# A change to a kernel

A Trainium2 kernel in Tile. Each change is traced through the code before it is run; then its result is given, and at the end why.

## The inputs

The reference program's inputs, by name, type and shape:

~~~text
x: float32 [64, 1024, 14, 14]
L0_conv_w1: float32 [256, 1024, 1, 1]
L0_conv_b1: float32 [256]
L0_conv_g1: float32 [256]
L0_conv_be1: float32 [256]
L0_conv_w2: float32 [256, 256, 3, 3]
L0_conv_b2: float32 [256]
L0_conv_g2: float32 [256]
L0_conv_be2: float32 [256]
L0_conv_w3: float32 [1024, 256, 1, 1]
L0_conv_b3: float32 [1024]
L0_conv_g3: float32 [1024]
L0_conv_be3: float32 [1024]
L0_conv_residual_scale: float32 [1]
L1_conv_w1: float32 [256, 1024, 1, 1]
L1_conv_b1: float32 [256]
L1_conv_g1: float32 [256]
L1_conv_be1: float32 [256]
L1_conv_w2: float32 [256, 256, 3, 3]
L1_conv_b2: float32 [256]
L1_conv_g2: float32 [256]
L1_conv_be2: float32 [256]
L1_conv_w3: float32 [1024, 256, 1, 1]
L1_conv_b3: float32 [1024]
L1_conv_g3: float32 [1024]
L1_conv_be3: float32 [1024]
L1_conv_residual_scale: float32 [1]
~~~

## The kernel

This version passes the check below. Parts that the changes do not touch are left out, as marked.

~~~python
import itertools
from contextlib import ExitStack
from functools import partial
import concourse.bass as bass
import concourse.tile as tile
from concourse import masks, mybir
from concourse._compat import with_exitstack
FP = mybir.dt.float32
AF = mybir.ActivationFunctionType
ALU = mybir.AluOpType
P = 128
N, C, H, W = 64, 1024, 14, 14
HW = H * W
M = 256
CS = C // P
MS = M // P
G = 2
T = N // G
PX = G * HW
WH = W // 2
EPS = 1e-5
NPX = N * HW
CH = 2
NT = NPX // (CH * P)
NZT = 4
LAG = 14
GI = 8
NG = N // GI
GPX = GI * HW
RT, NF, NK = 4, 6, 5
LINE = GI * W
BUFS = dict(u=3, t=3, r=4, sums=4, ms=3, f=2)
D0, D1D2, D3, D1, D2 = range(NK)
B1, G1, BE1, B2, G2, BE2 = (MS * i for i in range(6))
B3, G3, BE3 = (6 * MS + CS * i for i in range(3))
RS = 6 * MS + 3 * CS
NPAR = RS + 1
NROW = M
@with_exitstack
def bottlenecks(ctx: ExitStack, tc: tile.TileContext, x, w1s, w2s, w3s, pars, out):
    nc = tc.nc
    keep = ctx.enter_context(tc.tile_pool(name="keep", bufs=1))
    small = ctx.enter_context(tc.tile_pool(name="small", bufs=2))
    dram = ctx.enter_context(tc.tile_pool(name="dram", bufs=1, space=bass.MemoryType.DRAM))
    y_all = keep.tile([P, MS, NPX], FP, tag="y", name="y")
    y_grp = y_all.rearrange("p s (g h l) -> p s g h l", g=NG, h=H)
    mids = [dram.tile([P, CS * PX], FP, tag=f"mid{t}", name=f"mid{t}") for t in range(T)]
    us = [
        [dram.tile([P, MS, MS, NK, P], FP, tag=f"u{b}_{i}", name=f"u{b}_{i}") for i in range(NF)] for b in range(2)
    ]
    def two(t, s):
        j = t % (GI // G)
        return y_grp[:, s, t // (GI // G), :, j * G * W : (j + 1) * G * W]
    class Psum:
        def __init__(self, scope, cycle, **bufs):
            self.pool = scope.enter_context(tc.tile_pool(name="psum", bufs=1, space=bass.MemoryType.PSUM))
            self.cycle, self.bufs = itertools.cycle(cycle), bufs
        def tile(self, n=PX, tag=None):
            tag = tag or next(self.cycle)
            return self.pool.tile([P, 512], FP, tag=tag, name=tag, bufs=self.bufs.get(tag, 1))[:, :n]
    def load_x(pool, b, t, parts=1):
        xt = pool.tile([P, CS, PX], FP, tag="x", name=f"x_{b}_{t}")
        n = CS // parts
        for i in range(parts):
            nc.sync.dma_start(
                out=xt[:, i * n : (i + 1) * n, :].rearrange("p s f -> p (s f)"),
                in_=(x[t] if b == 0 else mids[t])[:, i * n * PX : (i + 1) * n * PX],
            )
        return xt
    def load_w1(pool, b):
        w = pool.tile([P, MS, 2, CS // 2, P], FP, tag="w1", name=f"w1_{b}")
        for h in range(2):
            for o in range(MS):
                nc.scalar.dma_start(out=w[:, o, h], in_=w1s[b][:, o, h])
        return w
    def combine(pool, name, a):
        s = [pool.tile(a[0][0].shape, FP, tag=f"{name}s{i}", name=f"{name}s{i}") for i in range(4)]
        tc.keep_in_program_order(nc.vector.tensor_add(s[0], a[1][0], a[1][1]))
        nc.vector.tensor_sub(s[1], s[0], a[0][0])
        tc.keep_in_program_order(nc.vector.tensor_sub(s[2], a[0][0], a[1][0]))
        nc.vector.tensor_sub(s[3], a[0][1], s[1])
        return a, s
    def combine_w1(pool, w):
        return combine(pool, "w1", [[w[:, o, h] for h in range(2)] for o in range(MS)])
    def combine_w3(pool, w):
        n = CS // 2
        return combine(pool, "w3", [[w[:, s, o * n : (o + 1) * n] for s in range(MS)] for o in range(2)])
    def load_w3(pool, b):
        w = pool.tile([P, MS, CS, P], FP, tag="w3", name=f"w3_{b}")
        nc.sync.dma_start(out=w, in_=w3s[b])
        return w
    def matmul(*args, **kw):
        tc.keep_in_program_order(nc.tensor.matmul(*args, **kw))
    def filters(b, s, o, spare):
        first, second = spare
        w = 3 * P
        g = first[:, : 3 * w].rearrange("p (r m) -> p r m", r=3)
        even, quad = first[:, 3 * w : 4 * w], first[:, 4 * w : 5 * w]
        nc.sync.dma_start(out=g, in_=w2s[b][:, s, o])
        tc.keep_in_program_order(nc.vector.tensor_add(even, g[:, 0], g[:, 2]))
        nc.scalar.activation(even, even, AF.Copy, scale=-1.0 / 6)
        tc.keep_in_program_order(
            nc.vector.scalar_tensor_tensor(quad, g[:, 2], 4.0, g[:, 0], ALU.mult, ALU.add)
        )
        nc.scalar.activation(quad, quad, AF.Copy, scale=1.0 / 24)
        n = NK * P
        for i in range(NF):
            u = second[:, (i - 1) * n : i * n] if 0 < i < NF - 1 else first[:, 3 * w :][:, (2 * w if i == 0 else 0) :]
            u = u[:, :n].rearrange("p (k m) -> p k m", k=NK)
            r = u[:, 0:3, :].rearrange("p k m -> p (k m)")
            if i in (0, NF - 1):
                nc.scalar.activation(r, g[:, 0 if i == 0 else 2], AF.Copy, scale=0.25 if i == 0 else 1.0)
            else:
                base, by = ((even, -1.0 / 6), (even, 1.0 / 6), (quad, 1.0 / 12), (quad, -1.0 / 12))[i - 1]
                nc.vector.scalar_tensor_tensor(r, g[:, 1], by, base, ALU.mult, ALU.add)
            nc.vector.tensor_sub(
                u[:, D1 : D2 + 1], u[:, D0 : D3 + 1 : D3 - D0], u[:, D1D2 : D1D2 + 1].to_broadcast([P, 2, P])
            )
            nc.gpsimd.dma_start(out=us[b][i][:, s, o], in_=u)
    class Seven:
        def bank(self, tag):
            return self.psum.tile(self.n, self.prefix + tag)
        def p1(self):
            self.y = self.bank("y")
            yield from self.product(self.y, self.a[0][0], self.b[0][0], True)
            self.after1()
        def p2(self):
            self.x = self.bank("x")
            yield from self.product(self.x, self.a[0][1], self.b[1][0], True)
            self.after2()
        def p3(self):
            yield from self.product(self.p, self.s[3], self.b[1][1], False)
            self.after3()
        def p4(self):
            yield from self.product(self.y, self.a[1][1], self.t4, False)
            self.after4()
        def p5(self):
            self.p = self.bank("p")
            yield from self.product(self.p, self.s[0], self.t1, True)
            self.after5()
        def p6(self):
            yield from self.product(self.y, self.s[1], self.t2, False)
            self.after6()
        def p7(self):
            yield from self.product(self.y, self.s[2], self.t3, False)
            self.after7()
    def stream(items):
        before = None
# ... lines 149 to 163 left out
    def act(*args, **kw):
        tc.keep_in_program_order(nc.scalar.activation(*args, **kw))
    class Conv1(Seven):
        prefix = "a"
        def __init__(self, psum, pool, xs, ts, w1, par, stats):
            self.psum, self.pool, self.ts, self.par, self.stats = psum, pool, ts, par, stats
            self.a, self.s = w1
            self.n = n = len(xs) * PX // 2
            px = [slice(0, n)] * 2 if len(xs) == 2 else [slice(0, n), slice(n, 2 * n)]
            self.b = [
                [xt[:, h * CS // 2 : (h + 1) * CS // 2, p] for xt, p in zip((xs[0], xs[-1]), px)] for h in range(2)
            ]
        def sum(self, i):
            return self.pool.tile([P, CS // 2, self.n], FP, tag=f"at{i}", name=f"at{i}")
        def product(self, bank, w, b, start):
            n = CS // 2
            for i in range(n):
                matmul(bank, w[:, i, :], b[:, i, :], start=start and i == 0, stop=i == n - 1, skip_group_check=True)
                yield
        def saved(self, tag):
            v = self.pool.tile([P, self.n], FP, tag=tag, name=tag)
            act(v, self.y, AF.Copy)
            return v
        def end(self):
            if self.ts[-1] == T - 1 - len(self.ts):
                summarize(self.stats, T // 2 - 1, T - len(self.ts), PX)
        def result(self, o, i, bank, more=None):
            bias = self.par[:, B1 + o : B1 + o + 1]
            if len(self.ts) == 2:
# ... lines 193 to 203 left out
        def after1(self):
            self.u1 = self.saved("au1")
            self.t1, self.t2, self.t3 = (self.sum(i) for i in range(1, 4))
            nc.vector.tensor_sub(self.t3, self.b[1][1], self.b[0][1])
            nc.vector.tensor_add(self.t2, self.t3, self.b[0][0])
            nc.vector.tensor_sub(self.t1, self.b[0][1], self.b[0][0])
        def after2(self):
            self.result(0, 0, self.x, self.u1)
        def after3(self):
            self.result(0, 1, self.p, self.u2)
        def after4(self):
            self.result(1, 0, self.y)
        def after5(self):
            pass
        def after6(self):
            self.u2 = self.saved("au2")
            self.t4 = self.sum(4)
            nc.vector.tensor_sub(self.t4, self.b[1][0], self.t2)
        def after7(self):
            self.result(1, 1, self.p, self.saved("au3"))
    class Conv3(Seven):
        prefix = "c"
        def __init__(self, psum, pool, xt, q, ys, sums, w3, aff, to):
            self.psum, self.pool, self.xt, self.n = psum, pool, xt, PX // 2
            self.o, self.to = (q, q + CS // 2), to
            (a, s), (self.scale, self.shift) = w3, aff
            self.a, self.s = [[w[:, q] for w in row] for row in a], [w[:, q] for w in s]
            self.b, (self.t1, self.t2, self.t3, self.t4) = ys, sums
            self.u12 = pool.tile([P, PX], FP, tag="cu12", name="cu12", bufs=2)
        def product(self, bank, w, b, start):
            matmul(
                bank.rearrange("p (h l) -> p h l", l=G * W), w, b, start=start, stop=True, skip_group_check=True
            )
            yield
        def saved(self, v, row):
            o = self.o[row]
            act(v, self.y, AF.Identity, scale=self.scale[:, o : o + 1])
            return v
        def part(self, row, i):
            return self.xt[:, self.o[row], i * self.n : (i + 1) * self.n]
        def add(self, row, i, bank):
            o, v = self.o[row], self.part(row, i)
            nc.vector.scalar_tensor_tensor(v, bank, self.scale[:, o : o + 1], v, ALU.mult, ALU.add)
        def relu(self, row):
            o = self.o[row]
            v = self.xt[:, o, :]
            act(v, v, AF.Relu, bias=self.shift[:, o : o + 1])
        def after1(self):
            self.saved(self.u12[:, : self.n], 0)
        def after6(self):
            self.saved(self.u12[:, self.n :], 0)
        def after2(self):
            self.add(0, 0, self.x)
        def after5(self):
            self.add(1, 1, self.p)
        def after7(self):
            u3 = self.saved(self.pool.tile([P, self.n], FP, tag="cu3", name="cu3", bufs=2), 1)
            nc.gpsimd.tensor_add(self.part(1, 1), self.part(1, 1), u3)
        def after3(self):
            self.add(0, 1, self.p)
            v = self.xt[:, self.o[0], :]
            nc.gpsimd.tensor_add(v, v, self.u12)
        def after4(self):
            self.add(1, 0, self.y)
        def end(self):
            for row in range(2):
                self.relu(row)
            if self.to is not None:
                nc.scalar.dma_start(out=self.to, in_=self.xt.rearrange("p s f -> p (s f)"))
    def plain_conv1(psum, t, xt, a, par, stats):
        banks = [psum.tile() for o in range(MS)]
        for h in range(2):
            for o, ps in enumerate(banks):
                for s in range(CS // 2):
                    matmul(ps, a[o][h][:, s], xt[:, h * CS // 2 + s], start=h + s == 0, stop=h + s == CS // 2)
        for o, ps in enumerate(banks):
            y = two(t, o)
            nc.scalar.activation(
                y, ps.rearrange("p (h l) -> p h l", h=H), AF.Identity, bias=par[:, B1 + o : B1 + o + 1]
            )
            nc.vector.bn_stats(stats[:, o, t, :], y)
    def norm(s, y, aff):
        scale, shift = aff
        nc.scalar.activation(y, y, AF.Relu, bias=shift[:, s : s + 1], scale=scale[:, s : s + 1])
    def norm_vector(s, y, aff):
        scale, shift = aff
        nc.vector.tensor_scalar(y, y, scale[:, s : s + 1], shift[:, s : s + 1], ALU.mult, ALU.add)
        nc.vector.tensor_scalar(y, y, 0.0, None, ALU.max)
    def conv2(psum, pool, b, par, aff, stats):
        pairs = [(g, p) for g in range(NG) for p in ((1, 2), (3, 4), (0, NF - 1))]
        def rows(g, s, k, first, end):
            return y_grp[:, s, g, 4 * first + k - 1 : 4 * end + k - 4 : 4, :]
        def new(tag):
            return pool.tile([P, MS, RT, LINE], FP, tag=tag, name=tag, bufs=BUFS.get(tag, 1))
        def last(to, g, k, by, s=slice(0, MS)):
            nc.scalar.activation(to[:, s, RT - 1, :], y_grp[:, s, g, 4 * (RT - 1) + k - 1, :], AF.Copy, scale=by)
        def stt(to, a, by, c):
            nc.vector.scalar_tensor_tensor(to, a, by, c, ALU.mult, ALU.add)
        def combine(g, pair, between=None):
            full = RT - 1
            ra, rb = new("r"), new("r")
            made = []
            def ready(r):
                i = pair[len(made)]
                lines = (full if i == NF - 1 else RT) * GI
                r = r.rearrange("p s r (i w) -> p s (r i) w", i=GI)[:, :, :lines]
                sums = pool.tile([P, MS, RT * GI, WH], FP, tag="sums", name="sums", bufs=BUFS["sums"])[:, :, :lines]
                nc.vector.tensor_add(sums, r[:, :, :, WH:], r[:, :, :, :WH])
                u = pool.tile([P, MS, MS, NK, P], FP, tag="u", name="u", bufs=BUFS["u"])
                nc.sync.dma_start(out=u, in_=us[b][i])
                made.append((i, lines, r, sums, u))
            both = slice(0, MS)
            if pair[0] == 1:
                t1, t2 = new("t"), new("t")
                slots = [both] if between is None else [slice(s, s + 1) for s in range(MS)]
                for part in slots:
                    if part.start:
                        between()
                    last(t1, g, 2, -4.0, part)
                    last(t2, g, 1, -4.0, part)
                    for s in range(part.start, part.stop):
                        stt(t1[:, s, :full], rows(g, s, 2, 0, full), -4.0, rows(g, s, 4, 0, full))
                        stt(t2[:, s, :full], rows(g, s, 1, 0, full), -4.0, rows(g, s, 3, 0, full))
                    nc.vector.tensor_add(ra[:, part], t1[:, part], t2[:, part])
                ready(ra)
                nc.vector.tensor_sub(rb, t1, t2)
                ready(rb)
            elif pair[0] == 3:
                t3, t4 = new("t"), new("t")
                last(t3, g, 2, -1.0)
                last(t4, g, 1, -1.0)
                for t, k in ((t3, 4), (t4, 3)):
                    ins = nc.vector.tensor_sub(
                        t[:, :, :full], rows(g, both, k, 0, full), rows(g, both, k - 2, 0, full)
                    )
                    if g == 0:
                        tc.keep_in_program_order(ins)
                stt(ra, t4, 2.0, t3)
                ready(ra)
                stt(rb, t4, -2.0, t3)
                ready(rb)
            else:
                last(ra, g, 2, -5.0)
                for s in range(MS):
                    stt(ra[:, s, :full], rows(g, s, 2, 0, full), -5.0, rows(g, s, 4, 0, full))
                    stt(rb[:, s, :full], rows(g, s, 3, 0, full), -5.0, rows(g, s, 5, 0, full))
                for s in range(MS):
                    stt(ra[:, s, 1:], rows(g, s, 0, 1, RT), 4.0, ra[:, s, 1:])
                    stt(rb[:, s, :full], rows(g, s, 1, 0, full), 4.0, rb[:, s, :full])
                ready(ra)
                ready(rb)
            return made
        def products(made, first):
            done = []
            for i, lines, r, sums, u in made:
                n = lines * WH
                m = psum.tile(2 * RT * GI * WH).rearrange("p (o n) -> p o n", o=MS)
                eos = [psum.tile(2 * RT * GI * WH).rearrange("p (q n) -> p q n", q=2) for o in range(MS)]
                def shared(o, s):
                    nc.tensor.matmul(
                        m[:, o, :n], u[:, s, o, D1D2], sums[:, s].rearrange("p l c -> p (l c)"),
                        start=(s == 0), stop=(s == MS - 1),
                    )
                def columns(o, s, part):
                    odd, even = (eos[o][:, q, :n].rearrange("p (l c) -> p l c", c=WH) for q in range(2))
                    to, k, v = (
                        (odd, D1, r[:, s, :, WH:]),
                        (odd[:, :, : WH - 1], D3, r[:, s, :, WH + 1 :]),
                        (even, D2, r[:, s, :, :WH]),
                        (even[:, :, 1:], D0, r[:, s, :, : WH - 1]),
                    )[part]
                    start = s == 0 and part % 2 == 0
                    stop = s == MS - 1 and part % 2 == 1
                    if by_slot:
                        start, stop = s + part == 0, s == MS - 1 and part == 3
                    nc.tensor.matmul(to, u[:, s, o, k], v, start=start, stop=stop, skip_group_check=by_slot)
                by_slot = first and not done
                if by_slot:
                    order = [(s, o, part) for s in range(MS) for o in range(MS) for part in range(4)]
                    order += [(s, o, None) for o in range(MS) for s in range(MS)]
                else:
                    order = [
                        (s, o, part) for o in range(MS) for part in (None, 0, 1, 2, 3) for s in range(MS)
                    ]
                for s, o, part in order:
                    if part is None:
                        shared(o, s)
                    else:
                        columns(o, s, part)
                ms = pool.tile([P, MS, RT * GI * WH], FP, tag="ms", name="ms", bufs=BUFS["ms"])
                if i == 1:
                    for o in range(MS):
                        nc.scalar.activation(
                            ms[:, o, :n], m[:, o, :n], AF.Identity, bias=par[:, B2 + o : B2 + o + 1]
                        )
                else:
                    nc.scalar.activation(ms[:, :, :n], m[:, :, :n], AF.Copy)
                done.append((n, lines, ms, eos))
            return done
        def column(item, f, o):
            n, lines, ms, eos = item
            nc.vector.tensor_tensor(
                f[:, o].rearrange("p r (i q c) -> p q (r i) c", i=GI, q=2)[:, :, :lines],
                eos[o][:, :, :n].rearrange("p q (l c) -> p q l c", c=WH),
                ms[:, o, None, :n].to_broadcast([P, 2, n]).rearrange("p q (l c) -> p q l c", c=WH),
                ALU.add,
            )
        def finish(g, pair, done, acc):
            fa, fb = new("f"), new("f")
            out_rows = [y_grp[:, :, g, k::4, :] for k in range(4)]
            full = RT - 1
            def stat(o, k):
                nc.vector.bn_stats(stats[:, o, 4 * g + k, :], out_rows[k][:, o])
            if pair[0] in (1, 3):
                for item, f in zip(done, (fa, fb)):
                    for o in range(MS):
                        column(item, f, o)
            if pair[0] == 1:
                acc = new("fa"), new("fb")
                nc.vector.tensor_add(acc[0], fa, fb)
                nc.vector.tensor_sub(acc[1], fa, fb)
            elif pair[0] == 3:
                a, d = acc
                c, e = new("fc"), new("fd")
                nc.vector.tensor_add(c, fa, fb)
                nc.vector.tensor_sub(e, fa, fb)
                for o in range(MS):
                    stt(out_rows[1][:, o], e[:, o], 2.0, d[:, o])
                    stt(out_rows[2][:, o], c[:, o, :full], 4.0, a[:, o, :full])
                nc.vector.tensor_add(a, a, c)
                stt(d[:, :, :full], e[:, :, :full], 8.0, d[:, :, :full])
                for o in range(MS):
                    stat(o, 1)
                    stat(o, 2)
            else:
                for item, f, more, k in zip(done, (fa, fb), acc, (0, 3)):
                    n = RT if k == 0 else full
                    for o in range(MS):
                        column(item, f, o)
                        nc.vector.tensor_add(out_rows[k][:, o], more[:, o, :n], f[:, o, :n])
                        stat(o, k)
                if g == NG - 2:
                    summarize(stats, 4 * (NG // 2), 4 * (NG - 1), GPX // 4)
            return acc
        half = 8
        norm(0, y_grp[:, 0, 0], aff)
        norm_vector(1, y_grp[:, 1, 0, :half], aff)
        ahead = combine(*pairs[0], lambda: norm(1, y_grp[:, 1, 0, half:], aff))
        acc = None
        for k, (g, pair) in enumerate(pairs):
            if pair[0] == 1 and g + 1 < NG:
                for s in range(MS):
                    norm(s, y_grp[:, s, g + 1], aff)
            now, ahead = ahead, combine(*pairs[k + 1]) if k + 1 < len(pairs) else None
            acc = finish(g, pair, products(now, k == 0), acc)
    def conv3(psum, t, o, w3):
        ps = psum.tile()
        for s in range(MS):
            matmul(
                ps.rearrange("p (h l) -> p h l", h=H), w3[:, s, o, :], two(t, s), start=(s == 0), stop=(s == MS - 1)
            )
        return ps
    def gram(psum, pool, aff, crow, beside):
        g0, g1 = psum.tile(M + 1, "cp"), psum.tile(P + 1, "ap")
        zts = [pool.tile([P, CH, M + 1], FP, tag=f"zt{i}", name=f"zt{i}") for i in range(NZT)]
# ... lines 469 to 471 left out
        def products(k, zt):
            for c in range(CH):
                first, last = k == 0 and c == 0, k == NT - 1 and c == CH - 1
                nc.tensor.matmul(g0, zt[:, c, 0:P], zt[:, c, :], start=first, stop=last)
                nc.tensor.matmul(g1, zt[:, c, P:M], zt[:, c, P:], start=first, stop=last)
        before = None
        for k in range(NT):
# ... lines 479 to 486 left out
            tp = psum.tile(CH * M)
# ... lines 488 to 503 left out
    def conv3_stats(psum, one, pool, grams, w3, ccol, mv):
        g0p, g1p = grams
        g0 = one.tile([P, M + 1], FP, tag="g0", name="g0")
        g1 = one.tile([P, P + 1], FP, tag="g1", name="g1")
        off = one.tile([P, P], FP, tag="goff", name="goff")
        nc.vector.tensor_scalar(g0, g0p, 1.0 / NPX, None, ALU.mult)
        nc.scalar.activation(g1, g1p, AF.Copy, scale=1.0 / NPX)
        nc.vector.tensor_scalar(off, g0[:, P:M], 2.0, None, ALU.mult)
        m = one.tile([P, MS, 2], FP, tag="zmean", name="zmean")
# ... lines 513 to 515 left out
        quad = psum.tile(3 * CS, "ax").rearrange("p (o k) -> p o k", k=3)
        ones = one.tile([P, 1], FP, tag="ones", name="ones")
        nc.vector.memset(ones, 1.0)
        half = CS // 2
        q = pool.tile([P, MS, C], FP, tag="x", name="q")
        for h in range(2):
            cols = slice(h * half, (h + 1) * half)
            t0, t1 = psum.tile(half * P), psum.tile(half * P)
# ... lines 524 to 535 left out
        r = small.tile([P, CS, 3], FP, tag="quad", name="quad")
        nc.vector.tensor_copy(r, quad)
        nc.vector.tensor_copy(mv[:, :, 0], r[:, :, 0])
        sq = small.tile([P, CS], FP, tag="sq", name="sq")
        nc.vector.tensor_mul(sq, r[:, :, 1], r[:, :, 1])
        nc.vector.tensor_sub(mv[:, :, 1], r[:, :, 2], sq)
    def residual(psum, pool, b, t, w3, aff, made=()):
        scale, shift = aff
        xt = load_x(pool, b, t)
        to = mids[t] if b == 0 else out[t]
# ... lines 546 to 558 left out
    def fused(psum, pool, xpool, first, w1, w3, aff, par, stats):
        xs = [first, load_x(xpool, 0, 1)]
        def last_convs():
            for t in range(1, T):
# ... lines 563 to 566 left out
                for i in range(4):
                    v = pool.tile([P, PX // 2], FP, tag=f"ct{i}", name=f"ct{i}", bufs=2 if i > 1 else 1)
# ... lines 569 to 576 left out
        def first_convs():
            for t in range(T):
                yield Conv1(psum, pool, xs[t : t + 1], (t,), w1, par, stats)
# ... lines 580 to 586 left out
    def stats_tile(n, name):
        return keep.tile([P, n, T, nc.vector.BN_STATS_DIM], FP, tag=f"stats{n}", name=name)
    def summarize(stats, half, end, count):
        n = stats.shape[1]
        mv = small.tile([P, n, 2, nc.vector.BN_AGGR_DIM], FP, tag=f"part{n}", name="part")
        bounds = 0, half, end
        for o in range(n):
            for h in range(2):
                nc.vector.bn_aggr(
                    mv[:, o, h, :], stats[:, o, bounds[h] : bounds[h + 1], :].rearrange("p t f -> p (t f)")
                )
        for h in range(2):
            to, c = stats[:, :, end - 1, 3 * h : 3 * h + 3], float(count * (bounds[h + 1] - bounds[h]))
            nc.vector.memset(to[:, :, 0:1], c)
            nc.vector.tensor_copy(to[:, :, 1:2], mv[:, :, h, 0:1])
            nc.vector.tensor_scalar(to[:, :, 2:3], mv[:, :, h, 1:2], c, None, ALU.mult)
    def aggregate(stats, first):
        n = stats.shape[1]
        mv = small.tile([P, n, nc.vector.BN_AGGR_DIM], FP, tag=f"mv{n}", name="mv")
        for o in range(n):
            nc.vector.bn_aggr(mv[:, o, :], stats[:, o, first:, :].rearrange("p t f -> p (t f)"))
        return mv
    def affine(mv, n, par, g, be, conv_bias=None):
        def tl(name):
            return small.tile([P, n], FP, tag=f"{name}{n}", name=name)
        v, sd, r, q = tl("v"), tl("sd"), tl("r"), tl("q")
        nc.scalar.activation(sd, mv[:, :, 1], AF.Sqrt, bias=eps)
        nc.vector.tensor_scalar(v, mv[:, :, 1], EPS, None, ALU.add)
        nc.vector.reciprocal(r, sd)
        nc.vector.tensor_mul(q, r, v)
        nc.vector.scalar_tensor_tensor(q, q, -0.5, r, ALU.mult, ALU.mult)
        nc.vector.scalar_tensor_tensor(r, q, 1.5, r, ALU.add, ALU.mult)
        scale, shift = tl("scale"), tl("shift")
        nc.vector.tensor_mul(scale, r, par[:, g : g + n])
        if conv_bias is None:
            off = mv[:, :, 0]
        else:
            off = tl("off")
            bias = par[:, conv_bias : conv_bias + n]
            nc.vector.tensor_add(off, mv[:, :, 0], bias)
            nc.vector.tensor_sub(off, off, bias)
        nc.vector.scalar_tensor_tensor(shift, off, -1.0, scale, ALU.mult, ALU.mult)
        nc.vector.tensor_add(shift, shift, par[:, be : be + n])
        return scale, shift
    def softplus(par):
        a = par[:, RS : RS + 1]
        def tl(name):
            return small.tile([P, 1], FP, tag=name, name=name)
# ... lines 635 to 651 left out
    ident = keep.tile([P, P], FP, tag="ident", name="ident")
    eps = keep.tile([P, 1], FP, tag="eps", name="eps")
# ... lines 654 to 656 left out
    with tc.tile_pool(name="first", bufs=1) as one, tc.tile_pool(
        name="first_x", bufs=4
    ) as xpool, ExitStack() as scope:
        psum = Psum(scope, ["ps"], ps=4, ay=2)
        w1 = load_w1(one, 0)
        pair = [load_x(xpool, 0, t, 4 if t == 0 else 2) for t in range(2)]
        for b in range(2):
            p = keep.tile([P, NPAR], FP, tag=f"par{b}", name=f"par{b}")
# ... lines 665 to 670 left out
        def items():
            for t in range(2, T, 2):
                xs = [load_x(xpool, 0, t + i) for i in range(2)]
                yield Conv1(psum, one, xs, (t, t + 1), w1, par[0], stats1)
                if t % 4 == 2 and t // 4 < MS * MS:
                    piece = t // 4
                    spare = y_all[:, piece % MS, NPX // 2 :].rearrange("p (i f) -> i p f", i=2)
                    filters(0, piece // MS, piece % MS, spare)
        for _ in stream(items()):
            pass
    for b in range(2):
        pb = par[b]
        sp = softplus(pb)
        ccol = keep.tile([P, MS], FP, tag="ccol", name="ccol")
        nc.vector.tensor_scalar(ccol, pb[:, BE2 : BE2 + MS], 0.0, None, ALU.max)
        aff = affine(aggregate(stats1, T - 3 + b), MS, pb, G1, BE1)
        stats2 = stats_tile(MS, f"stats2_{b}")
        with tc.tile_pool(name=f"conv2_{b}", bufs=1) as pool, ExitStack() as scope:
            conv2(Psum(scope, ["ps"], ps=8), pool, b, pb, aff, stats2)
        with tc.tile_pool(name=f"last_{b}", bufs=1) as one, tc.tile_pool(
            name=f"last_x_{b}", bufs=4 if b == 0 else 5
        ) as xpool:
            w3 = load_w3(one, b)
            if b == 0:
                w1 = load_w1(one, b + 1)
            aff = affine(aggregate(stats2, 4 * (NG - 1) - 1), MS, pb, G2, BE2)
            with ExitStack() as scope:
                if b == 0:
                    psum = Psum(scope, ["cy", "ay", "cx", "cy", "ay"], cy=2, ay=2)
                else:
                    psum = Psum(scope, ["ps"], ps=5)
                with tc.tile_pool(name=f"gram_{b}", bufs=1) as pool:
                    crow = pool.tile([P, M], FP, tag="crow", name="crow")
                    nc.sync.dma_start(out=crow, in_=pars[b][:, NPAR:])
                    tc.keep_in_program_order(nc.vector.tensor_scalar(crow, crow, 0.0, None, ALU.max))
                    def piece(s, o):
                        spare = [xpool.tile([P, CS * PX], FP, tag="x", name="spare") for i in range(2)]
                        filters(1, s, o, spare)
# ... lines 709 to 715 left out
                    mv3 = small.tile([P, CS, nc.vector.BN_AGGR_DIM], FP, tag="mv3", name="mv3")
# ... lines 717 to 726 left out
                with tc.tile_pool(name=f"conv1_{b + 1}", bufs=1) as pool:
                    fused(psum, pool, xpool, first, *weights, aff, par[b + 1], stats1)
def kernel(**inputs):
# ... lines 730 to 732 left out
    def packed(b):
        def get(name):
            return np.asarray(inputs[f"L{b}_conv_{name}"])
        cols = [get(n).reshape(P, MS) for n in ("b1", "g1", "be1", "b2", "g2", "be2")]
# ... lines 737 to 749 left out
    aps = {
        k: nc.dram_tensor(k, v.shape, mybir.dt.from_np(v.dtype), kind="ExternalInput").ap()
        for k, v in arrays.items()
    }
    out = nc.dram_tensor("out", (T, P, CS * PX), FP, kind="ExternalOutput").ap()
# ... lines 755 to 762 left out
~~~

## The check

Each version is built for the chip and then run in the instruction-level simulator with its race detector on. The run must end, and the outputs must be finite and agree with the reference within bounds. A version can fail by a data race, a semaphore race, a deadlock, NaN or inf, wrong values, a read of memory that it has not written, or a refusal by the build. The simulator fills memory that was never written with NaN and refuses most reads of bytes that still belong to an earlier tile. Tile gives a tile its slot at its first write; tiles of one tag take their slots in the order in which the code first writes them, while other ready work may be reordered; a deadlock over slots is found when the kernel is built.

## Change 1, to the kernel above

~~~diff
--- before.py
+++ after.py
@@ -27,10 +27,15 @@
 GI = 8
 NG = N // GI
 GPX = GI * HW
-RT, NF, NK = 4, 6, 5
+RT, NF = 4, 6
 LINE = GI * W
-BUFS = dict(u=3, t=3, r=4, sums=4, ms=3, f=2)
-D0, D1D2, D3, D1, D2 = range(NK)
+BUFS = dict(u=3, t=3, r=4, sums=4, diffs=2, v=2, ms=3, f=2)
+PARTS = 5
+FOUR = 3, 4, 5
+NKS = [4 if i in FOUR else 5 for i in range(NF)]
+NK = max(NKS)
+D0, D1D2, D3, D1, D2 = range(5)
+D0M2, SUM, DIFF, D3M1 = range(4)
 B1, G1, BE1, B2, G2, BE2 = (MS * i for i in range(6))
 B3, G3, BE3 = (6 * MS + CS * i for i in range(3))
 RS = 6 * MS + 3 * CS
@@ -46,7 +51,8 @@
     y_grp = y_all.rearrange("p s (g h l) -> p s g h l", g=NG, h=H)
     mids = [dram.tile([P, CS * PX], FP, tag=f"mid{t}", name=f"mid{t}") for t in range(T)]
     us = [
-        [dram.tile([P, MS, MS, NK, P], FP, tag=f"u{b}_{i}", name=f"u{b}_{i}") for i in range(NF)] for b in range(2)
+        [dram.tile([P, MS, MS, NKS[i], P], FP, tag=f"u{b}_{i}", name=f"u{b}_{i}") for i in range(NF)]
+        for b in range(2)
     ]
     def two(t, s):
         j = t % (GI // G)
@@ -104,18 +110,32 @@
         )
         nc.scalar.activation(quad, quad, AF.Copy, scale=1.0 / 24)
         n = NK * P
+        rest = first[:, 5 * w + n :]
+        bases = {1: (even, -1.0 / 6), 2: (even, 1.0 / 6), 3: (quad, 1.0 / 12), 4: (quad, -1.0 / 12)}
         for i in range(NF):
-            u = second[:, (i - 1) * n : i * n] if 0 < i < NF - 1 else first[:, 3 * w :][:, (2 * w if i == 0 else 0) :]
-            u = u[:, :n].rearrange("p (k m) -> p k m", k=NK)
-            r = u[:, 0:3, :].rearrange("p k m -> p (k m)")
-            if i in (0, NF - 1):
-                nc.scalar.activation(r, g[:, 0 if i == 0 else 2], AF.Copy, scale=0.25 if i == 0 else 1.0)
+            u = second[:, (i - 1) * n :] if i in bases else first[:, 3 * w :][:, (2 * w if i == 0 else 0) :]
+            u = u[:, : NKS[i] * P].rearrange("p (k m) -> p k m", k=NKS[i])
+            row, by = g[:, 0 if i == 0 else 2], 0.25 if i == 0 else 1.0
+            if i in bases:
+                base, by = bases[i]
+                row = rest[:, :w] if i in FOUR else u[:, 0:3, :].rearrange("p k m -> p (k m)")
+                nc.vector.scalar_tensor_tensor(row, g[:, 1], by, base, ALU.mult, ALU.add)
+                by = 1.0
+            if i in FOUR:
+                r0, r1, r2 = (row[:, k * P : (k + 1) * P] for k in range(3))
+                ends = rest[:, w : w + P]
+                nc.vector.tensor_add(ends, r0, r2)
+                nc.vector.tensor_add(u[:, SUM], ends, r1)
+                nc.vector.tensor_sub(u[:, DIFF], ends, r1)
+                nc.scalar.activation(u[:, SUM : DIFF + 1], u[:, SUM : DIFF + 1], AF.Copy, scale=0.5 * by)
+                nc.scalar.activation(u[:, D0M2], r0, AF.Copy, scale=-by)
+                nc.scalar.activation(u[:, D3M1], r2, AF.Copy, scale=by)
             else:
-                base, by = ((even, -1.0 / 6), (even, 1.0 / 6), (quad, 1.0 / 12), (quad, -1.0 / 12))[i - 1]
-                nc.vector.scalar_tensor_tensor(r, g[:, 1], by, base, ALU.mult, ALU.add)
-            nc.vector.tensor_sub(
-                u[:, D1 : D2 + 1], u[:, D0 : D3 + 1 : D3 - D0], u[:, D1D2 : D1D2 + 1].to_broadcast([P, 2, P])
-            )
+                if i not in bases:
+                    nc.scalar.activation(u[:, 0:3, :].rearrange("p k m -> p (k m)"), row, AF.Copy, scale=by)
+                nc.vector.tensor_sub(
+                    u[:, D1 : D2 + 1], u[:, D0 : D3 + 1 : D3 - D0], u[:, D1D2 : D1D2 + 1].to_broadcast([P, 2, P])
+                )
             nc.gpsimd.dma_start(out=us[b][i][:, s, o], in_=u)
     class Seven:
         def bank(self, tag):
@@ -290,7 +310,12 @@
         nc.vector.tensor_scalar(y, y, scale[:, s : s + 1], shift[:, s : s + 1], ALU.mult, ALU.add)
         nc.vector.tensor_scalar(y, y, 0.0, None, ALU.max)
     def conv2(psum, pool, b, par, aff, stats):
-        pairs = [(g, p) for g in range(NG) for p in ((1, 2), (3, 4), (0, NF - 1))]
+        pairs = [(g, p) for g in range(NG) for p in ((1, 2), (3, 4), (NF - 1, 0))]
+        full = RT - 1
+        moments = small.tile([P, MS, 2, NG - 2], FP, tag="moments", name="moments")
+        center = small.tile([P, MS], FP, tag="center", name="center")
+        first_stats = pool.tile([P, MS, PARTS, nc.vector.BN_STATS_DIM], FP, tag="first_stats", name="first_stats")
+        idle = pool.tile([P, GPX], FP, tag="idle", name="idle")
         def rows(g, s, k, first, end):
             return y_grp[:, s, g, 4 * first + k - 1 : 4 * end + k - 4 : 4, :]
         def new(tag):
@@ -300,18 +325,33 @@
         def stt(to, a, by, c):
             nc.vector.scalar_tensor_tensor(to, a, by, c, ALU.mult, ALU.add)
         def combine(g, pair, between=None):
-            full = RT - 1
             ra, rb = new("r"), new("r")
             made = []
-            def ready(r):
-                i = pair[len(made)]
-                lines = (full if i == NF - 1 else RT) * GI
+            def ready(i, r):
+                lines = (full if i in (3, 4) else RT) * GI
                 r = r.rearrange("p s r (i w) -> p s (r i) w", i=GI)[:, :, :lines]
-                sums = pool.tile([P, MS, RT * GI, WH], FP, tag="sums", name="sums", bufs=BUFS["sums"])[:, :, :lines]
+                def half(tag):
+                    v = pool.tile([P, MS, RT * GI, WH], FP, tag=tag, name=tag, bufs=BUFS[tag])
+                    return v[:, :, :lines]
+                sums, diffs = half("sums"), None
                 nc.vector.tensor_add(sums, r[:, :, :, WH:], r[:, :, :, :WH])
-                u = pool.tile([P, MS, MS, NK, P], FP, tag="u", name="u", bufs=BUFS["u"])
+                if i in FOUR:
+                    diffs = half("diffs")
+                    nc.vector.tensor_sub(diffs, r[:, :, :, :WH], r[:, :, :, WH:])
+                    v = pool.tile([P, MS, RT * GI, W], FP, tag="v", name="v", bufs=BUFS["v"])[:, :, :lines]
+                    for s in range(MS):
+                        q = r[:, s].rearrange("p l (q c) -> p l q c", q=2)
+                        nc.vector.tensor_sub(
+                            v[:, s, :, 1 : W - 1].rearrange("p l (q c) -> p l q c", q=2),
+                            q[:, :, :, 1:], q[:, :, :, : WH - 1],
+                        )
+                    nc.scalar.activation(v[:, :, :, 0], r[:, :, :, 0], AF.Copy)
+                    nc.scalar.activation(v[:, :, :, W - 1], r[:, :, :, W - 1], AF.Copy, scale=-1.0)
+                    r = v
+                u = pool.tile([P, MS * MS * NK * P], FP, tag="u", name="u", bufs=BUFS["u"])
+                u = u[:, : MS * MS * NKS[i] * P].rearrange("p (s o k m) -> p s o k m", s=MS, o=MS, m=P)
                 nc.sync.dma_start(out=u, in_=us[b][i])
-                made.append((i, lines, r, sums, u))
+                made.append((i, lines, r, sums, diffs, u))
             both = slice(0, MS)
             if pair[0] == 1:
                 t1, t2 = new("t"), new("t")
@@ -319,53 +359,59 @@
                 for part in slots:
                     if part.start:
                         between()
-                    last(t1, g, 2, -4.0, part)
-                    last(t2, g, 1, -4.0, part)
+                    last(t1, g, 2, -3.0, part)
+                    last(t2, g, 1, -3.0, part)
                     for s in range(part.start, part.stop):
                         stt(t1[:, s, :full], rows(g, s, 2, 0, full), -4.0, rows(g, s, 4, 0, full))
                         stt(t2[:, s, :full], rows(g, s, 1, 0, full), -4.0, rows(g, s, 3, 0, full))
                     nc.vector.tensor_add(ra[:, part], t1[:, part], t2[:, part])
-                ready(ra)
+                ready(1, ra)
                 nc.vector.tensor_sub(rb, t1, t2)
-                ready(rb)
+                ready(2, rb)
             elif pair[0] == 3:
-                t3, t4 = new("t"), new("t")
-                last(t3, g, 2, -1.0)
-                last(t4, g, 1, -1.0)
+                t3, t4 = (new("t")[:, :, :full] for i in range(2))
                 for t, k in ((t3, 4), (t4, 3)):
-                    ins = nc.vector.tensor_sub(
-                        t[:, :, :full], rows(g, both, k, 0, full), rows(g, both, k - 2, 0, full)
-                    )
+                    ins = nc.vector.tensor_sub(t, rows(g, both, k, 0, full), rows(g, both, k - 2, 0, full))
                     if g == 0:
                         tc.keep_in_program_order(ins)
-                stt(ra, t4, 2.0, t3)
-                ready(ra)
-                stt(rb, t4, -2.0, t3)
-                ready(rb)
+                stt(ra[:, :, :full], t4, 2.0, t3)
+                ready(3, ra)
+                stt(rb[:, :, :full], t4, -2.0, t3)
+                ready(4, rb)
             else:
-                last(ra, g, 2, -5.0)
+                last(ra, g, 2, -4.0)
+                last(rb, g, 1, -1.0)
                 for s in range(MS):
+                    stt(rb[:, s, :full], rows(g, s, 3, 0, full), -5.0, rows(g, s, 5, 0, full))
                     stt(ra[:, s, :full], rows(g, s, 2, 0, full), -5.0, rows(g, s, 4, 0, full))
-                    stt(rb[:, s, :full], rows(g, s, 3, 0, full), -5.0, rows(g, s, 5, 0, full))
+                for s in range(MS):
+                    stt(rb[:, s, :full], rows(g, s, 1, 0, full), 4.0, rb[:, s, :full])
+                ready(NF - 1, rb)
                 for s in range(MS):
                     stt(ra[:, s, 1:], rows(g, s, 0, 1, RT), 4.0, ra[:, s, 1:])
-                    stt(rb[:, s, :full], rows(g, s, 1, 0, full), 4.0, rb[:, s, :full])
-                ready(ra)
-                ready(rb)
+                ready(0, ra)
             return made
         def products(made, first):
             done = []
-            for i, lines, r, sums, u in made:
+            for i, lines, r, sums, diffs, u in made:
                 n = lines * WH
-                m = psum.tile(2 * RT * GI * WH).rearrange("p (o n) -> p o n", o=MS)
-                eos = [psum.tile(2 * RT * GI * WH).rearrange("p (q n) -> p q n", q=2) for o in range(MS)]
-                def shared(o, s):
+                four = i in FOUR
+                def bank():
+                    return psum.tile(2 * RT * GI * WH).rearrange("p (o n) -> p o n", o=MS)
+                less = bank() if four else None
+                m = bank()
+                eos = [bank() for o in range(MS)]
+                def shared(to, k, v, o, s):
                     nc.tensor.matmul(
-                        m[:, o, :n], u[:, s, o, D1D2], sums[:, s].rearrange("p l c -> p (l c)"),
+                        to[:, o, :n], u[:, s, o, k], v[:, s].rearrange("p l c -> p (l c)"),
                         start=(s == 0), stop=(s == MS - 1),
                     )
                 def columns(o, s, part):
                     odd, even = (eos[o][:, q, :n].rearrange("p (l c) -> p l c", c=WH) for q in range(2))
+                    if four:
+                        to, k, v = ((odd, D3M1, r[:, s, :, WH:]), (even, D0M2, r[:, s, :, :WH]))[part]
+                        nc.tensor.matmul(to, u[:, s, o, k], v, start=(s == 0), stop=(s == MS - 1))
+                        return
                     to, k, v = (
                         (odd, D1, r[:, s, :, WH:]),
                         (odd[:, :, : WH - 1], D3, r[:, s, :, WH + 1 :]),
@@ -378,18 +424,28 @@
                         start, stop = s + part == 0, s == MS - 1 and part == 3
                     nc.tensor.matmul(to, u[:, s, o, k], v, start=start, stop=stop, skip_group_check=by_slot)
                 by_slot = first and not done
-                if by_slot:
-                    order = [(s, o, part) for s in range(MS) for o in range(MS) for part in range(4)]
-                    order += [(s, o, None) for o in range(MS) for s in range(MS)]
+                each = list(itertools.product(range(MS), range(MS)))
+                if four:
+                    for to, k, v in ((less, DIFF, diffs), (m, SUM, sums)):
+                        for o, s in each:
+                            shared(to, k, v, o, s)
+                    for o in range(MS):
+                        for part in range(2):
+                            for s in range(MS):
+                                columns(o, s, part)
+                elif by_slot:
+                    for s, o in each:
+                        for part in range(4):
+                            columns(o, s, part)
+                    for o, s in each:
+                        shared(m, D1D2, sums, o, s)
                 else:
-                    order = [
-                        (s, o, part) for o in range(MS) for part in (None, 0, 1, 2, 3) for s in range(MS)
-                    ]
-                for s, o, part in order:
-                    if part is None:
-                        shared(o, s)
-                    else:
-                        columns(o, s, part)
+                    for o in range(MS):
+                        for s in range(MS):
+                            shared(m, D1D2, sums, o, s)
+                        for part in range(4):
+                            for s in range(MS):
+                                columns(o, s, part)
                 ms = pool.tile([P, MS, RT * GI * WH], FP, tag="ms", name="ms", bufs=BUFS["ms"])
                 if i == 1:
                     for o in range(MS):
@@ -397,25 +453,34 @@
                             ms[:, o, :n], m[:, o, :n], AF.Identity, bias=par[:, B2 + o : B2 + o + 1]
                         )
                 else:
-                    nc.scalar.activation(ms[:, :, :n], m[:, :, :n], AF.Copy)
-                done.append((n, lines, ms, eos))
+                    nc.scalar.activation(ms[:, :, :n], (less if four else m)[:, :, :n], AF.Copy)
+                done.append((four, lines, m, ms, eos))
             return done
+        def halves(f, lines):
+            return f.rearrange("p o r (i q c) -> p o q (r i) c", i=GI, q=2)[:, :, :, :lines]
+        def shared_part(item, f):
+            four, lines, m, ms, eos = item
+            if four:
+                a, l = (v[:, :, : lines * WH].rearrange("p o (l c) -> p o l c", c=WH) for v in (m, ms))
+                for q, op in enumerate((ALU.subtract, ALU.add)):
+                    nc.vector.tensor_tensor(halves(f, lines)[:, :, q], a, l, op)
         def column(item, f, o):
-            n, lines, ms, eos = item
-            nc.vector.tensor_tensor(
-                f[:, o].rearrange("p r (i q c) -> p q (r i) c", i=GI, q=2)[:, :, :lines],
-                eos[o][:, :, :n].rearrange("p q (l c) -> p q l c", c=WH),
-                ms[:, o, None, :n].to_broadcast([P, 2, n]).rearrange("p q (l c) -> p q l c", c=WH),
-                ALU.add,
-            )
+            four, lines, m, ms, eos = item
+            n = lines * WH
+            to = more = halves(f, lines)[:, o]
+            if not four:
+                more = ms[:, o, None, :n].to_broadcast([P, 2, n]).rearrange("p q (l c) -> p q l c", c=WH)
+            nc.vector.tensor_tensor(to, eos[o][:, :, :n].rearrange("p q (l c) -> p q l c", c=WH), more, ALU.add)
         def finish(g, pair, done, acc):
             fa, fb = new("f"), new("f")
             out_rows = [y_grp[:, :, g, k::4, :] for k in range(4)]
-            full = RT - 1
-            def stat(o, k):
-                nc.vector.bn_stats(stats[:, o, 4 * g + k, :], out_rows[k][:, o])
+            to = {0: first_stats, NG - 1: stats[:, :, 1:]}.get(g)
+            def stat(o, k, lines):
+                if to is not None:
+                    nc.vector.bn_stats(to[:, o, k, :], lines[:, o])
             if pair[0] in (1, 3):
                 for item, f in zip(done, (fa, fb)):
+                    shared_part(item, f)
                     for o in range(MS):
                         column(item, f, o)
             if pair[0] == 1:
@@ -423,28 +488,66 @@
                 nc.vector.tensor_add(acc[0], fa, fb)
                 nc.vector.tensor_sub(acc[1], fa, fb)
             elif pair[0] == 3:
-                a, d = acc
-                c, e = new("fc"), new("fd")
+                a, d = (v[:, :, :full] for v in acc)
+                fa, fb = (v[:, :, :full] for v in (fa, fb))
+                c, e = (new(tag)[:, :, :full] for tag in ("fc", "fd"))
                 nc.vector.tensor_add(c, fa, fb)
                 nc.vector.tensor_sub(e, fa, fb)
                 for o in range(MS):
-                    stt(out_rows[1][:, o], e[:, o], 2.0, d[:, o])
-                    stt(out_rows[2][:, o], c[:, o, :full], 4.0, a[:, o, :full])
+                    stt(out_rows[1][:, o, :full], e[:, o], 2.0, d[:, o])
+                    stt(out_rows[2][:, o], c[:, o], 4.0, a[:, o])
                 nc.vector.tensor_add(a, a, c)
-                stt(d[:, :, :full], e[:, :, :full], 8.0, d[:, :, :full])
+                stt(d, e, 8.0, d)
                 for o in range(MS):
-                    stat(o, 1)
-                    stat(o, 2)
+                    stat(o, 1, out_rows[1][:, :, :full])
+                    stat(o, 2, out_rows[2])
             else:
-                for item, f, more, k in zip(done, (fa, fb), acc, (0, 3)):
-                    n = RT if k == 0 else full
-                    for o in range(MS):
-                        column(item, f, o)
-                        nc.vector.tensor_add(out_rows[k][:, o], more[:, o, :n], f[:, o, :n])
-                        stat(o, k)
-                if g == NG - 2:
-                    summarize(stats, 4 * (NG // 2), 4 * (NG - 1), GPX // 4)
+                a, d = acc
+                end = y_grp[:, :, g, H - 1]
+                shared_part(done[0], fa)
+                for o in range(MS):
+                    column(done[0], fa, o)
+                    nc.vector.tensor_add(out_rows[3][:, o], d[:, o, :full], fa[:, o, :full])
+                    stat(o, 3, out_rows[3])
+                nc.vector.tensor_add(end, d[:, :, full], fa[:, :, full])
+                for o in range(MS):
+                    stat(o, 4, end)
+                if g == NG - 1:
+                    merge()
+                for o in range(MS):
+                    column(done[1], fb, o)
+                    nc.vector.tensor_add(out_rows[0][:, o], a[:, o], fb[:, o])
+                    stat(o, 0, out_rows[0])
+                if g == 0:
+                    begin()
             return acc
+        def entry(half, count, mean, var):
+            to = stats[:, :, 0, 3 * half : 3 * half + 3]
+            nc.vector.memset(to[:, :, 0], float(count))
+            nc.vector.tensor_copy(to[:, :, 1], mean)
+            nc.vector.tensor_scalar(to[:, :, 2], var, float(count), None, ALU.mult)
+        def begin():
+            mv = small.tile([P, MS, nc.vector.BN_AGGR_DIM], FP, tag="mv_first", name="mv_first")
+            for o in range(MS):
+                nc.vector.bn_aggr(mv[:, o, :], first_stats[:, o].rearrange("p t f -> p (t f)"))
+            nc.vector.tensor_scalar(center, mv[:, :, 0], -1.0, None, ALU.mult)
+            entry(0, GPX, mv[:, :, 0], mv[:, :, 1])
+        def moment(g, o, k):
+            nc.scalar.activation(
+                idle, y_all[:, o, g * GPX : (g + 1) * GPX], (AF.Identity, AF.Square)[k], bias=center[:, o : o + 1],
+                accum_out=moments[:, o, k, g - 1 : g],
+            )
+        def merge():
+            n = GPX * (NG - 2)
+            m = small.tile([P, MS, 2], FP, tag="m12", name="m12")
+            for o in range(MS):
+                nc.vector.tensor_reduce(m[:, o], moments[:, o], mybir.AxisListType.X, ALU.add)
+            nc.vector.tensor_scalar(m, m, 1.0 / n, None, ALU.mult)
+            var = small.tile([P, MS], FP, tag="m12var", name="m12var")
+            nc.vector.tensor_mul(var, m[:, :, 0], m[:, :, 0])
+            nc.vector.tensor_sub(var, m[:, :, 1], var)
+            nc.vector.tensor_sub(m[:, :, 0], m[:, :, 0], center)
+            entry(1, n, m[:, :, 0], var)
         half = 8
         norm(0, y_grp[:, 0, 0], aff)
         norm_vector(1, y_grp[:, 1, 0, :half], aff)
@@ -456,6 +559,9 @@
                     norm(s, y_grp[:, s, g + 1], aff)
             now, ahead = ahead, combine(*pairs[k + 1]) if k + 1 < len(pairs) else None
             acc = finish(g, pair, products(now, k == 0), acc)
+            if g > 1 and pair[0] in (1, 3):
+                for i in range(2):
+                    moment(g - 1, (1, 3).index(pair[0]), i)
     def conv3(psum, t, o, w3):
         ps = psum.tile()
         for s in range(MS):
@@ -684,7 +790,7 @@
         ccol = keep.tile([P, MS], FP, tag="ccol", name="ccol")
         nc.vector.tensor_scalar(ccol, pb[:, BE2 : BE2 + MS], 0.0, None, ALU.max)
         aff = affine(aggregate(stats1, T - 3 + b), MS, pb, G1, BE1)
-        stats2 = stats_tile(MS, f"stats2_{b}")
+        stats2 = keep.tile([P, MS, 1 + PARTS, nc.vector.BN_STATS_DIM], FP, tag="stats2", name=f"stats2_{b}")
         with tc.tile_pool(name=f"conv2_{b}", bufs=1) as pool, ExitStack() as scope:
             conv2(Psum(scope, ["ps"], ps=8), pool, b, pb, aff, stats2)
         with tc.tile_pool(name=f"last_{b}", bufs=1) as one, tc.tile_pool(
@@ -693,7 +799,7 @@
             w3 = load_w3(one, b)
             if b == 0:
                 w1 = load_w1(one, b + 1)
-            aff = affine(aggregate(stats2, 4 * (NG - 1) - 1), MS, pb, G2, BE2)
+            aff = affine(aggregate(stats2, 0), MS, pb, G2, BE2)
             with ExitStack() as scope:
                 if b == 0:
                     psum = Psum(scope, ["cy", "ay", "cx", "cy", "ay"], cy=2, ay=2)
~~~

### Trace

1. Hunks in order.
- Constants: NKS = [5,5,5,4,4,4], NK stays 5, FOUR = 3,4,5. BUFS gains `diffs=2, v=2`.
- `us`: DRAM tiles for i = 3,4,5 hold 4 slots.
- `filters`: adds scratch `rest` and a four-slot form.
- `conv2` head: pair (5,0) replaces (0,5); new tiles `moments`, `center`, `first_stats`, `idle`.
- `combine`: F(2,3) coefficients for the last row tile, plus `diffs`, `v` and a flat `u`.
- `products`: extra bank `less`.
- `finish`: `shared_part`, a separate row 13, new statistics.
- `begin`, `moment`, `merge`, `entry` are added. `stats2` is [P,2,6,6], aggregated from entry 0.

2. Filter scratch. w = 384, n = 640, and each half of the spare is 3136 elements. `g` is 0..1152, `even` 1152..1536, `quad` 1536..1920, u0 1920..2560. `rest` starts at 2560 and uses 384+128, ending at 3072. `second` ends at 3*640+512 = 2432. Filter 5 writes 1152..1664 over `even` and `quad`, but is last in the loop, and its row `g[:, 2]` is 768..1152. For i=3 and i=4 `rest` is reused in program order, which Tile tracks. Every slot of `u[:, 0:4]` is written before the DMA: D0M2, SUM and DIFF, D3M1. No unwritten DRAM slot is loaded later, since `u` takes exactly NKS[i] slots.

3. Column algebra. From the five-slot form, q=0 holds columns 2c+1 and q=1 columns 2c. For the pair (2c, 2c+1) let d0=q0[c-1], d1=q1[c], d2=q0[c], d3=q1[c+1]. `sums` = d1+d2 and `diffs` = d2-d1. `v[1..6]` = q0[c]-q0[c-1] and `v[7..12]` = q1[c+1]-q1[c]; v[0] = q0[0], v[13] = -q1[6]. So `v[:WH]` = d2-d0 and `v[WH:]` = d3-d1, with zero padding at both ends. D0M2 = -r0 gives (d0-d2)r0 for even columns; D3M1 = r2 gives -(d1-d3)r2 for odd ones. SUM and DIFF carry 0.5. `shared_part` subtracts for q=0 and adds for q=1. This is exactly F(2,3).

4. Row algebra for tile 3, rows 11,12,13 and zero. With filters g0/4, -(g0+g1+g2)/6, -(g0-g1+g2)/6 and g2, F(2,3) needs inputs 4(d0-d2), -3(d1+d2), 3(d1-d2), and -d1 for filter 5. The code gives `last(ra, g, 2, -4.0)` plus `stt(ra[:, s, 1:], rows(g, s, 0, 1, RT), 4.0, ...)` (rows 3,7,11), t1±t2 with -3, and `last(rb, g, 1, -1.0)`. Row 12 = m0+m1+m2 through `a` at index 3, left alone by pair 3 because `a` is sliced to 3 there. Row 13 = m1-m2+m5 through `end`. Filters 3 and 4 skip tile 3. The bias enters only with i == 1, once per output row. Full tiles keep the old formulas.

5. Are the reordered results matched? `made` is (5, rb), (0, ra), and `done[0]` goes to rows 3 and 13, `done[1]` to row 0. Rows 0,4,8,12 need four lines and `fb` has 32 lines. Rows 1,5,9 are written in pair 3, row 13 in the last pair. All 14 rows are written. Combine of the last pair is traced before pair 3 overwrites rows, so the write-after-read dependencies hold.

6. Shapes. `halves(...)[:, :, q]` is [P,2,24 or 32,7]; `a` and `l` match it. One input is PSUM, the other `ms` in SBUF, as the Trainium skill's PSUM page requires of a Vector instruction (at most one tensor input from PSUM). `column` reads one PSUM bank and, for a four-slot item, `to` in place, element for element. The `v` subtraction is [P,lines,2,6] on each side.

7. PSUM. Each tile is 448 fp32 of 512. Pair (1,2) takes 6 banks, (3,4) takes 8, (5,0) takes 7, with 8 slots. First writes for a four-slot item run less, m, eos0, eos1. In `m` and `less`, o=0 ends before o=1 starts. In `eos[o]` the odd half finishes before the even half's start clears the bits, as the PSUM page states for a bank's zero region. Could even s=0 overtake odd s=1, since `v` is produced per s? That would drop a partial sum. Both write the same bank of one tile, and Tile gives two TensorE instructions there queue order; besides, the shared products precede them and `v` is made a pair ahead. The `by_slot` item is i=1, with its old order.

8. Slots and deadlock. Combine of (5,0) is traced before products of (3,4). With two `v` slots, v5 waits for v3's readers, which are later in the code. Do those readers wait for v5? Products(3) needs v3, sums3, diffs3 and u3, all from earlier combine work, and banks freed by work earlier in the code. v5's subtraction is not marked for program order, so it can wait while TensorE proceeds. `u` already had this form: four live uses over three slots. r5 and r0 can take the slots of r3 and r4, last read in combine(3,4), where `r = v`. finish(3,4) waits only for the row reads of combine(5,0), none behind v5 by data. No cycle appears; `diffs` behaves the same.

9. Statistics. Group 0 fills `first_stats` k=0..4 (448,336,336,336,112 = 1568). `begin` sets `center` = -mean and entry half 0. `moment` runs for g=2..7 on group g-1 = 1..6: o=0 after pair 1, o=1 after pair 3, columns 0..5. All 24 cells are filled before `merge` in group 7's last pair. `merge` computes var = E2-E1² before m0 is shifted by -center, giving mean0+m0. Group 7 goes to entries 1..5 and entry 0 has both halves. Counts are 1568+6*1568+1568 = 12544. Does `accum_out` start from memory? The activation page describes a sum of the results along the free dimension into the engine's accumulator, not a read of `moments`. Identity and Square with a pointer bias are ordinary.

10. Read of `center` before writing? `begin` at g=0 precedes the first moment at g=2. `idle` is only written. `small` has two slots per tag, for `center` and `moments` one for each b.

11. SBUF bytes in conv2. y 100352; u 30720; t 10752; r 14336; sums 7168; ms 5376; f 7168; fa..fd 14336; diffs 3584; v 7168; idle 6272; first_stats 240. Sum 207472. Of about 208 KiB (224 KiB less 16 KiB), about 5,400 remain. Keep adds ident 512, pars about 320, eps and ccol 64, stats 1536: 3088 left after rounding. Printed `small` tags, rounded to 32 bytes and doubled, take near 1800, and softplus (left out) a few [P,1] tiles. The printed total fits, within a few hundred bytes to 1 KiB; the exact total cannot be formed.

12. `stats2` tag: before, `stats_tile(MS, ...)` also gave tag "stats2", so any stats1 on that tag shares the slot at the maximum size as before. The place of its last read is unchanged: `aggregate(stats2, 0)`.

13. Weighing. Algebra, ranges, banks and slots close. The remaining risks are the tight SBUF sum and, less so, the order of the column groups over `v`, the riskiest new access; the queue order within one bank closes the latter. The forecast is a pass.

Verdict before the run: it passes the check (chance of passing: 80 in 100).

### Result

The version passed the check.

## Why change 1 passed

A near version read memory that it had not written, or went out of bounds:

~~~text
RuntimeError: Attempt to read data for sbuf tensor moments_1258 (id: 170) accessed memory that's partially uninitialized
~~~

From that version to this one:

~~~diff
--- before.py
+++ after.py
@@ -502,6 +502,4 @@
                     stat(o, 1, out_rows[1][:, :, :full])
                     stat(o, 2, out_rows[2])
-                if g == NG - 1:
-                    merge()
             else:
                 a, d = acc
@@ -515,4 +513,6 @@
                 for o in range(MS):
                     stat(o, 4, end)
+                if g == NG - 1:
+                    merge()
                 for o in range(MS):
                     column(done[1], fb, o)
~~~

`merge()` reduces all of `moments` with `tensor_reduce(m[:, o], moments[:, o], ...)`. The cells are written by `moment(g - 1, (1, 3).index(pair[0]), i)`, which stands after `finish(...)` in the loop body. The `o` = 1 cells of group 6 are therefore written only after `finish` of group 7's (3, 4) pair has been issued.

In the passing version `merge()` stands in the `else` branch under `if g == NG - 1`, so it runs in `finish` of the (5, 0) pair, one trip later. All 24 cells per partition have writers earlier in the code by then, and Tile orders the reduce behind them.

The near version called `merge()` at the end of the pair-3 branch, inside the very `finish` that precedes those writes. Two of the 24 cells, `moments[:, 1, 0, 5]` and `moments[:, 1, 1, 5]`, had no earlier writer, so no write-to-read dependency could be recorded. Its message names `moments` and says "partially uninitialized", which fits 22 cells written and two not. The rule comes from the code's order and the check's statement on memory never written.

On a chip. No chip run of this version is shown, and a pass in the simulator leaves that open.

The trace in hindsight. The forecast was right. Step 9 decided it: "All 24 cells are filled before `merge` in group 7's last pair" recounts as 2 × 2 × 6, with the last two written after group 7's (3, 4) pair.

Step 11 is false in one number: "3088 left after rounding". That figure is counted from exactly 208 KiB and leaves `first_stats` at 240 bytes; padded to 32 it takes 256, and about 2,900 remain.

Step 11 also rested on an estimate of the `small` tags and on `softplus`, which is left out. The pass settles that the pools fit, that no slot cycle stops the build, and that the column and row algebra stays within the check's bounds. Step 13 called `v` the riskiest access, while the near run failed on `moments`.

To carry over. When statistics gathered one loop trip late are merged inside a function that the same trip calls before the gathering, list the last write of each cell and check that the merge call comes after it in code order.
